# A change to a kernel

A Trainium2 kernel in raw Bass. Each change is traced through the code before it is run; then its result is given, and at the end why.

## The inputs

From the reference program:

~~~python
kernel_name = 'mk_perceiver_d1_seqx_r2_f9faf3'
~~~

The reference program's inputs, by name, type and shape:

~~~text
x: float32 [16, 64, 512]
ctx_1024: float32 [16, 512, 512]
L0_xattn_Wq: float32 [512, 1024]
L0_xattn_bq: float32 [1024]
L0_xattn_Wk: float32 [512, 1024]
L0_xattn_bk: float32 [1024]
L0_xattn_Wv: float32 [512, 1024]
L0_xattn_bv: float32 [1024]
L0_xattn_Wo: float32 [1024, 512]
L0_xattn_bo: float32 [512]
L0_xattn_ln_gamma: float32 [512]
L0_xattn_ln_beta: float32 [512]
L0_attn_Wq: float32 [512, 512]
L0_attn_bq: float32 [512]
L0_attn_Wk: float32 [512, 512]
L0_attn_bk: float32 [512]
L0_attn_Wv: float32 [512, 512]
L0_attn_bv: float32 [512]
L0_attn_Wo: float32 [512, 512]
L0_attn_bo: float32 [512]
L0_ffn_W1: float32 [8, 512, 2048]
L0_ffn_b1: float32 [8, 2048]
L0_ffn_W2: float32 [8, 2048, 512]
L0_ffn_b2: float32 [8, 512]
L0_ffn_Wr: float32 [512, 8]
L0_ffn_br: float32 [8]
~~~

## The kernel

This version passes the check below. Parts that the changes do not touch are left out, as marked.

~~~python
from contextlib import ExitStack
import numpy as np
import concourse.bass as bass
from concourse import mybir
F32 = mybir.dt.float32
F32R = mybir.dt.float32r
BF16 = mybir.dt.bfloat16
U32 = mybir.dt.uint32
I32 = mybir.dt.int32
ALU = mybir.AluOpType
ACT = mybir.ActivationFunctionType
AX = mybir.AxisListType.X
KB = 1024
P = 128
def perceiver_block(nc, a, out):
    B, TB, D = 16, 64, 512
    T = B * TB
    NT = T // P
    KD = D // P
# ... lines 20 to 25 left out
    E, HID = 8, 2048
# ... lines 27 to 30 left out
    with ExitStack() as stack:
        base = -(-nc.sbuf_base // 64) * 64
        def place(name, kb, shape, dt=F32):
            return nc.alloc_sbuf_tensor_at(name, shape, dt, offset=base + int(kb * KB))
        psum = stack.enter_context(nc.psum_tensor("psum", [P, 8, 512], F32))
        bank = [psum[:, i, :] for i in range(8)]
        small_at = [0]
        def small(name, shape, dt=F32):
# ... lines 39 to 45 stand in the diff
        bqc = small("bqc", [P, NJ])
        bqs = small("bqs", [P, NJ])
        bkc = small("bkc", [P, NJ])
        mv = small("mv", [P, NT, 2])
        rstd = small("rstd", [P, NT])
        nmr = small("nmr", [P, NT])
        bst = small("bst", [P, 4, 6])
        mv2 = small("mv2", [P, 4, 2])
        rstd2 = small("rstd2", [P, 4, 2])
        mhalf = small("mhalf", [P, 2])
        smn, ssum, srec = (small(n, [P, 3]) for n in ("smn", "ssum", "srec"))
# ... lines 57 to 73 stand in the diff
        Wv = [place(f"Wv{i}", c0 + 64 + 16 * i, [P, KD, HV], F32R) for i in range(2)]
        o = c0 + 108
        ctx = [[place(f"ctx{r}{i}", o + 16 * r + 8 * i, [P, KD, NKEY], F32R) for i in range(2)] for r in range(2)]
        xs = place("xs", o + 16, [P, NT, D])
        xnT = [place(f"xnT{i}", o + 32 + 16 * i, [P, KD, T], F32R) for i in range(2)]
        Wq = [place(f"Wq{i}", o + 64 + 16 * i, [P, KD, HV], F32R) for i in range(2)]
# ... lines 80 to 87 left out
        x1 = place("x1", c0 + 32, [P, NT, D])
        bob = place("bob", o + 80, [P, D])
        gab = place("gab", o + 82, [P, D])
        beb = place("beb", o + 84, [P, D])
        xr = [place(f"xr{r}", o + 86 + 2 * r, [P, D]) for r in range(2)]
        ya = [place(f"ya{r}", o + 90 + 2 * r, [P, D]) for r in range(2)]
        nxc = place("nxc", o + 94, [P, D])
        nxall = place("nxall", c0, [P, 2 * KD, T], F32R)
        Wa = [[place(f"Wa{w}{i}", o + 16 + 16 * w + 8 * i, [P, KD, D], F32R) for i in range(2)] for w in range(4)]
        s0 = c0 + 48
        absb = [place(f"absb{w}", s0 + 2 * w, [P, D]) for w in range(4)]
        cosb = place("cosb", s0 + 8, [P, D])
        sinb = place("sinb", s0 + 10, [P, D])
        wrp = place("wrp", s0 + 14, [P, KD, P])
        r0 = s0 + 16
        x2c = place("x2c", s0 + 20, [P, KD, P])
        qk = [place(f"qk{w}", s0 + 22 + 2 * w, [P, D]) for w in range(2)]
        rtmp = [place(f"rtmp{w}", s0 + 26 + 2 * w, [P, D]) for w in range(2)]
        vn = [place(f"vn{r}", s0 + 30 + 2 * r, [P, D]) for r in range(2)]
        qT2 = place("qT2", s0 + 34, [P, KD, P])
        kT2 = place("kT2", s0 + 36, [P, KD, P])
        P2 = [place(f"P2{r}", s0 + 38 + 2 * r, [P, 8, TB]) for r in range(2)]
        PT2 = [place(f"PT2{r}", s0 + 42 + 2 * r, [P, D]) for r in range(2)]
        s2 = o + 80
# ... lines 112 to 124 stand in the diff
        ys = xg
        slots = [(kb, kb + 4) for kb in ([o + 16 + 8 * i for i in range(6)] + [o, o + 8, s0, s0 + 28, s0 + 36])]
        slots += [(kb, kb + 4) for kb in (o + 64, o + 72, s0 + 8, s0 + 20)]
        slots.append((s0 + 44, c0 + 44))
        Wh = [[place(f"Wh{n}{i}", kb[i], [P, 1024], F32R) for i in range(2)] for n, kb in enumerate(slots)]
        e0 = o + 80
        gl = [place(f"gl{r}", e0 + 2 * r, [P, WIDE]) for r in range(2)]
        hs = [[place(f"hs{r}{i}", e0 + 4 + 4 * r + 2 * i, [P, WIDE], F32R) for i in range(2)] for r in range(3)]
        def sem(name):
            return stack.enter_context(nc.semaphore(name))
# ... lines 135 to 152 left out
        mhalf_set, ident_in, columns_in = sem("mhalf_set"), sem("ident_in"), sem("columns_in")
        x_loaded = [sem(f"x_loaded{h}") for h in range(4)]
        raw_loaded = [sem(f"raw_loaded{r}") for r in range(4)]
        split_hi = sem("split_hi")
        split_done = [sem(f"split_done{r}") for r in range(4)]
        x_stats, x_pow, x_normal, bq_scaled = sem("x_stats"), sem("x_pow"), sem("x_normal"), sem("bq_scaled")
        xnT_psum, xnT_hi, xnT_lo = sem("xnT_psum"), sem("xnT_hi"), sem("xnT_lo")
        q_psum, q_done, bv_in, qbd_zero = sem("q_psum"), sem("q_done"), sem("bv_in"), sem("qbd_zero")
        k_psum, k_hi, k_lo, v_psum, v_done = (sem(n) for n in ("k_psum", "k_hi", "k_lo", "v_psum", "v_done"))
        qbd_hi, qbd_lo = sem("qbd_hi"), sem("qbd_lo")
        s_psum, s_max, s_exp, s_recip, p_done = (sem(n) for n in ("s_psum", "s_max", "s_exp", "s_recip", "p_done"))
        pT_psum, pT_done, o_psum, o_done = (sem(n) for n in ("pT_psum", "pT_done", "o_psum", "o_done"))
        c_vectors_in = sem("c_vectors_in")
        xr_loaded = [sem(f"xr_loaded{r}") for r in range(2)]
        oT_hi, oT_lo, c_res, c_bias, c_beta = (sem(n) for n in ("oT_hi", "oT_lo", "c_res", "c_bias", "c_beta"))
        c_psum, c_sum, ya_stat, ya_pow, c_norm = (sem(n) for n in ("c_psum", "c_sum", "ya_stat", "ya_pow", "c_norm"))
        x1_done, x1_stat, x1_pow, x1_shift = (sem(n) for n in ("x1_done", "x1_stat", "x1_pow", "x1_shift"))
        nx_done, nxT_psum, nxT_hi, nxT_lo = (sem(n) for n in ("nx_done", "nxT_psum", "nxT_hi", "nxT_lo"))
        d_vectors_in, r_in, router_zero = (sem(n) for n in ("d_vectors_in", "r_in", "router_zero"))
        qkv_psum, qk_done, rope_sin, rope_cos, rope_done = (sem(n) for n in ("qkv_psum", "qk_done", "rope_sin", "rope_cos", "rope_done"))
        v2_done = sem("v2_done")
        qkT_psum, qT2_done, kT2_done = sem("qkT_psum"), sem("qT2_done"), sem("kT2_done")
# ... lines 175 to 188 stand in the diff
        out_wide = [sem(f"out_wide{q}") for q in range(2 * E)]
        LAG = 2
        def chunk_share(width, c):
            return {NARROW: (2, 2), MIDDLE: (2, 1, 1), WIDE: (1, 1, 1, 1)}[width][c]
        def turned_at(i):
            return {7: 0, 9: 1, 11: 2, 13: 3}.get(i)
# ... lines 195 to 201 stand in the diff
                dst = raw[r][:] if len(src.shape) == 2 else raw[r][:].rearrange("p (a b) -> p a b", a=src.shape[1])
                if raw_turn[n]:
                    sp.wait_ge(split_done[r], raw_turn[n])
                sp.dma_start(dst, src).then_inc(raw_loaded[r], 16)
            sp.dma_start(ident[:], a["ident"]).then_inc(ident_in, 16)
            for h in range(4):
                sp.dma_start(xs[:, 2 * h:2 * h + 2, :], x_in[:, 2 * h:2 * h + 2, :]).then_inc(x_loaded[h], 16)
                if h < 3:
                    fetch(L_WQ + h, a["Wq"][h * P:(h + 1) * P, :])
            for dst, name in ((bqc, "bq"), (bkc, "bk"), (b1c, "b1")):
                sp.dma_start(dst[:], a[name]).then_inc(columns_in, 16)
# ... lines 213 to 220 left out
            sp.wait_ge(q_psum, 2 * NJ)
            sp.dma_start(bvb[:], a["bv"].partition_broadcast(P)).then_inc(bv_in, 16)
            for b in range(B):
                if b:
                    fetch_ctx(b)
                sp.dma_start(lists[b * WIDE:(b + 1) * WIDE, :], a["spare_rows"]).then_inc(spares_in, 16)
            for c in range(4):
                fetch(L_WO + c, wo_in[:, 2 * c:2 * c + 2, :])
            sp.wait_ge(o_psum, NS)
            for dst, name in ((bob, "bo"), (gab, "gamma"), (beb, "beta")):
                sp.dma_start(dst[:], a[name].partition_broadcast(P)).then_inc(c_vectors_in, 16)
            def residual(t):
                if t >= 2:
                    sp.wait_ge(c_bias, t - 1)
                    sp.wait_ge(c_beta, t - 1)
                sp.dma_start(xr[t % 2][:], x_in[:, t, :]).then_inc(xr_loaded[t % 2], 16)
            residual(0)
            for t in range(NT):
                w, c = divmod(t, 2)
                src = a[("aWq", "aWk", "aWv", "aWo")[w]].rearrange("(k p) n -> p k n", p=P)
                fetch(L_WA + t, src[:, 2 * c:2 * c + 2, :])
                if t == 1:
                    for v in range(4):
                        sp.dma_start(absb[v][:], a[("abq", "abk", "abv", "abo")[v]].partition_broadcast(P)).then_inc(d_vectors_in, 16)
# ... lines 245 to 251 stand in the diff
                if t + 1 < NT:
                    residual(t + 1)
            for i in range(3):
                fetch(w_load(0, i), w12[0, i])
            for t in range(NT - 1):
                store_seed(sp, t)
            fetch(w_load(0, 3), w12[0, 3])
            store_seed(sp, NT - 1)
            for i in range(4, NI):
                if i == 13:
                    sp.wait_ge(out_seeded, SEEDS)
                    sp.wait_ge(e_norm, NT)
# ... lines 264 to 267 left out
            sp.wait_ge(count_done, 2)
# ... lines 269 to 273 left out
        def store_seed(sp, t):
            sp.wait_ge(x2_done, t + 1)
            sp.dma_start(out[t * P:(t + 1) * P, :], x1[:, t, :]).then_inc(out_seeded, 16)
            if t < CH:
                sp.dma_start(out[T + t * P:T + (t + 1) * P, :], x1[:, t, :]).then_inc(out_seeded, 16)
        SEEDS = 16 * (NT + CH)
        def tensor_program(pe):
            def products(dst, pairs):
                for n, (l, r) in enumerate(pairs):
                    mm = pe.matmul(dst, l, r, start=n == 0, stop=n == len(pairs) - 1)
                return mm
# ... lines 285 to 291 left out
            def x_turn(t):
# ... lines 293 to 297 left out
                transposes(bank[t % 2], [xs[:, t, k * P:(k + 1) * P] for k in range(KD)]).then_inc(xnT_psum, 1)
            def project_q(half, j):
# ... lines 300 to 308 left out
                products(bank[2 + n % 2], split_pairs([(Wq[0][:, k, js], Wq[1][:, k, js]) for k in range(KD)],
                                                      [(xnT[0][:, k, c], xnT[1][:, k, c]) for k in range(KD)])).then_inc(q_psum, 1)
# ... lines 311 to 318 left out
            def project_v(n):
# ... lines 320 to 331 left out
                products(bank[2 + n % 2], split_pairs([pair(ctx[b % 2], slice(None), k, ks) for k in range(KD)],
                                                      [pair(Wv, slice(None), k, cs) for k in range(KD)])).then_inc(v_psum, 1)
            def project_k(n):
# ... lines 335 to 340 left out
                products(bank[n % 2], split_pairs([pair(Wk, slice(None), k, js) for k in range(KD)],
                                                  [pair(ctx[b % 2], slice(None), k) for k in range(KD)])).then_inc(k_psum, 1)
# ... lines 343 to 391 left out
            def c_normal(t):
# ... lines 393 to 395 left out
                transposes(bank[2 + t % 2], [nxc[:, k * P:(k + 1) * P] for k in range(KD)]).then_inc(nxT_psum, 1)
            def project(t, w):
# ... lines 398 to 415 left out
                products(bank[w], split_pairs([(nxall[:, k, rows], nxall[:, KD + k, rows]) for k in range(KD)],
                                              [pair(Wa[w], slice(None), k) for k in range(KD)])).then_inc(qkv_psum, 1)
# ... lines 418 to 440 left out
            def d_out(t):
# ... lines 442 to 444 left out
                products(bank[1], split_pairs([pair(o2, slice(None), g) for g in range(4)],
                                              [pair(Wa[3], slice(None), g) for g in range(4)])).then_inc(d_psum, 1)
            def turn_x2(t):
                pe.wait_ge(e_norm, t + 1)
                if t:
                    pe.wait_ge(slot_step, 3 * t)
                transposes(bank[7], [nx2[t % 3][:, k * P:(k + 1) * P] for k in range(KD)]).then_inc(x2T_psum, 1)
            def logits(t):
                if t == 0:
                    pe.wait_ge(r_in, 32)
                pe.wait_ge(x2T_done, t + 1)
# ... lines 456 to 463 stand in the diff
            def turn_p(t, pair_of):
                flat = P2[pair_of][:].rearrange("p j k -> p (j k)")
                pe.wait_ge(p2_done, 2 * t + pair_of + 1)
                if pair_of == 0:
                    pe.wait_ge(qT2_done, t + 1)
# ... lines 469 to 521 left out
            def turn_rows(q, c):
                pe.wait_ge(rows_in[c], 16 * (q + 1))
                if q or c:
                    pe.wait_ge(xgT_lo, CH * q + c)
                else:
                    pe.wait_ge(count_done, 2)
                    pe.wait_ge(slot_step, 3 * NT)
                transposes(bank[7], [xg[c][:, k * P:(k + 1) * P] for k in range(KD)]).then_inc(xgT_psum, 1)
            def up(q, i, width):
                n = NI * q + i
                loaded(w_load(q, i))
                if i == 0:
                    pe.wait_ge(xgT_lo, CH * q + width // P)
# ... lines 535 to 540 left out
                products(bank[n % 3][:, 0:width],
                         split_pairs([(Wh[i][0][:, k * P:(k + 1) * P], Wh[i][1][:, k * P:(k + 1) * P]) for k in range(KD)],
                                     [(rows[0][:, k], rows[1][:, k]) for k in range(KD)])).then_inc(h_psum, 1)
            def down(q, i, width):
# ... lines 545 to 547 left out
                if i == 0 and q:
                    pe.wait_ge(y_done, CH * q)
# ... lines 550 to 582 left out
        def vector_program(v):
# ... lines 584 to 602 left out
            def xnT_low(t):
                src = bank[t % 2].rearrange("p (k q) -> p k q", k=KD)
                dst = [x[:, :, t * P:(t + 1) * P] for x in xnT]
# ... lines 606 to 630 left out
            def build_qbd(b):
                for h in range(2):
                    rows, cols = slice(64 * h, 64 * h + 64), slice(64 * h, 64 * h + 64)
                    v.wait_ge(qbd_hi, 2 * b + h + 1)
                    v.tensor_tensor(qbd[b % 2][1][rows, :, cols], QO[rows, :, b * TB:(b + 1) * TB], qbd[b % 2][0][rows, :, cols],
                                    ALU.subtract).then_inc(qbd_lo, 1)
            def evict_v(n):
# ... lines 638 to 644 left out
                v.tensor_tensor(V[u % 3][:, kt, :], bank[2 + n % 2], bvb[:, cs], ALU.add).then_inc(v_done, 1)
# ... lines 646 to 649 left out
            for n in range(NS + 1):
# ... lines 651 to 655 left out
                if n >= 1:
                    m, r = n - 1, (n - 1) % 3
                    v.wait_ge(s_psum, m + 1)
                    v.tensor_reduce(smn[:, r:r + 1], bank[4 + m % 2], AX, ALU.max, negate=True).then_inc(s_max, 1)
                    v.wait_ge(s_exp, m + 1)
                    v.reciprocal(srec[:, r:r + 1], ssum[:, r:r + 1]).then_inc(s_recip, 1)
                    v.wait_ge(s_recip, m + 1)
                    v.tensor_scalar(Pr[m % 2][:], Pr[m % 2][:], srec[:, r:r + 1], None, ALU.mult).then_inc(p_done, 1)
# ... lines 664 to 670 left out
            def row_stats(src, ring, done, n, reads):
# ... lines 672 to 677 left out
                v.tensor_scalar(r[:, 0:1], m[:, 1:2], EPS, None, ALU.add).then_inc(done, 1)
            def oT_low(t):
                rows = slice(t * P, (t + 1) * P)
                v.wait_ge(oT_hi, t + 1)
                v.tensor_tensor(oT[t % 2][1][:], QO[:, :, rows], oT[t % 2][0][:], ALU.subtract).then_inc(oT_lo, 1)
            def shift(ring, pow_done, n, done):
                m, r = mv2[:, ring, :], rstd2[:, ring, :]
                v.wait_ge(pow_done, n + 1)
                v.scalar_tensor_tensor(r[:, 1:2], m[:, 0:1], -1.0, r[:, 0:1], ALU.mult, ALU.mult).then_inc(done, 1)
            def c_scale(t):
                r = t % 2
                v.wait_ge(ya_pow, t + 1)
                v.scalar_tensor_tensor(ya[r][:], ya[r][:], mv2[:, r, 0:1], gab[:], ALU.subtract, ALU.mult).then_inc(c_norm, 1)
                v.wait_ge(c_norm, t + 1)
                v.wait_ge(c_beta, t + 1)
                v.scalar_tensor_tensor(x1[:, t, :], ya[r][:], rstd2[:, r, 0:1], x1[:, t, :], ALU.mult, ALU.add).then_inc(x1_done, 1)
# ... lines 694 to 696 left out
            def nxT_low(t):
                src, rows = bank[2 + t % 2].rearrange("p (k q) -> p k q", k=KD), slice(t * P, (t + 1) * P)
                v.wait_ge(nxT_hi, t + 1)
                v.tensor_tensor(nxall[:, KD:2 * KD, rows], src, nxall[:, 0:KD, rows], ALU.subtract).then_inc(nxT_lo, 1)
            def turning(x):
                return x.rearrange("p (h d) -> p h d", d=HD2)[:, :, 10:30]
            def d_bias(t, w):
                v.wait_ge(qkv_psum, 3 * t + w + 1)
                if t == 0 and w == 0:
                    v.wait_ge(d_vectors_in, 96)
                if t:
                    v.wait_ge(qkT_psum, 2 * (t - 1) + w + 1)
                v.tensor_tensor(qk[w][:], bank[w], absb[w][:], ALU.add).then_inc(qk_done, 1)
            def d_rope(t, w):
# ... lines 711 to 716 left out
                v.tensor_tensor(te[:, :, :, 0], xe[:, :, :, 1], se[:, :, :, 0], ALU.mult).then_inc(rope_sin, 1)
                v.tensor_tensor(te[:, :, :, 1], xe[:, :, :, 0], se[:, :, :, 1], ALU.mult).then_inc(rope_sin, 1)
                v.wait_ge(rope_sin, 2 * n + 2)
                v.tensor_tensor(q, q, turning(cosb[:]), ALU.mult).then_inc(rope_cos, 1)
                v.wait_ge(rope_cos, n + 1)
                v.tensor_tensor(q, q, x, ALU.add).then_inc(rope_done, 1)
            oT_low(0)
            for t in range(NT + 2):
# ... lines 725 to 732 left out
                if t < NT:
                    v.wait_ge(c_bias, t + 1)
                    v.wait_ge(c_psum, t + 1)
                    v.tensor_tensor(ya[t % 2][:], bank[t % 2], ya[t % 2][:], ALU.add).then_inc(c_sum, 1)
                    row_stats(ya[t % 2][:], t % 2, ya_stat, t, (c_sum, t + 1))
            def d_max(t, pair_of):
# ... lines 739 to 742 left out
                v.tensor_reduce(mx2[:, pair_of, :], bank[5 + pair_of].rearrange("p (j k) -> p j k", j=8), AX, ALU.max).then_inc(s2_max, 1)
                v.wait_ge(s2_max, 2 * n + 1)
                v.tensor_scalar(nm2[:, pair_of, :], mx2[:, pair_of, :], -SCALE2, None, ALU.mult).then_inc(s2_max, 1)
            def d_share(t, pair_of):
                n = 2 * t + pair_of
                v.wait_ge(s2_exp, n + 1)
                v.reciprocal(rc2[:, pair_of, :], sm2[:, pair_of, :]).then_inc(s2_recip, 1)
# ... lines 750 to 796 stand in the diff
            def d_out(t):
                ring = t % 2
                v.wait_ge(d_psum, t + 1)
                v.wait_ge(x1_bias, t + 1)
                v.tensor_tensor(x1[:, t, :], bank[1], x1[:, t, :], ALU.add).then_inc(x2_done, 1)
                if t >= 2:
                    v.wait_ge(e_norm, t - 1)
# ... lines 804 to 808 left out
                v.tensor_scalar(rstd2[:, ring, 0:1], mv2[:, ring, 1:2], EPS, None, ALU.add).then_inc(x2_stat, 1)
            def norm_x2(t):
                ring = t % 2
                v.wait_ge(x2_pow, t + 1)
                if t >= 3:
                    v.wait_ge(x2T_psum, t - 2)
                    v.wait_ge(rows_sent[t % 3], sent(t - 3))
                v.tensor_scalar(nx2[t % 3][:, 0:D], x1[:, t, :], mv2[:, ring, 0:1], rstd2[:, ring, 0:1], ALU.subtract, ALU.mult).then_inc(e_norm, 1)
            def o2_low(t):
# ... lines 818 to 820 left out
                v.tensor_tensor(lo, both, hi, ALU.subtract).then_inc(o2_lo, 1)
            def split_low(q, i):
                split_lo(w_load(q, i), Wh[i][1][:], Wh[i][0][:])
            for i in range(NT + 2):
# ... lines 825 to 842 left out
                if d_on(i, 0):
# ... lines 844 to 846 left out
                    v.tensor_tensor(vn[i % 2][:], bank[2], absb[2][:], ALU.add).then_inc(v2_done, 1)
# ... lines 848 to 861 left out
            v.tensor_reduce(count[:, E:E + 1], bank[7][:, 272:272 + E], AX, ALU.max).then_inc(count_done, 1)
            def rows_low(q, c):
                src = bank[7].rearrange("p (k z) -> p k z", k=KD)
                hi, lo = (x[:, :, c * P:(c + 1) * P] for x in xgT[q % 2])
                v.wait_ge(xgT_hi, CH * q + c + 1)
                v.tensor_tensor(lo, src, hi, ALU.subtract).then_inc(xgT_lo, 1)
            def weighted(q, width):
                v.wait_ge(y_psum, NI * (q + 1))
                done = CH * q
# ... lines 871 to 877 stand in the diff
                    n = NI * q + i
                    if i < NI:
                        hi, lo = (x[:, 0:width] for x in hs[n % 3])
                        v.wait_ge(gelu_done, n + 1)
                        if n >= 3:
                            v.wait_ge(y_psum, n - 2)
                        v.tensor_copy(hi, gl[n % 2][:, 0:width]).then_inc(h_hi, 1)
                        v.wait_ge(h_hi, n + 1)
                        v.tensor_tensor(lo, gl[n % 2][:, 0:width], hi, ALU.subtract).then_inc(h_lo, 1)
# ... lines 887 to 918 left out
        def scalar_program(s):
            def split_high(n, hi):
# ... lines 921 to 923 left out
                s.activation(hi, src, ACT.Copy).then_inc(split_hi, 1)
            def normal(h):
                for t in (2 * h, 2 * h + 1):
                    if t % 2 == 0:
                        s.wait_ge(x_stats, 6 * h + 6)
                    s.activation(xs[:, t, :], xs[:, t, :], ACT.Identity, bias=nmr[:, t:t + 1], scale=rstd[:, t:t + 1]).then_inc(x_normal, 1)
            def xnT_high(t):
                src = bank[t % 2].rearrange("p (k q) -> p k q", k=KD)
                s.wait_ge(xnT_psum, t + 1)
                s.activation(xnT[0][:, :, t * P:(t + 1) * P], src, ACT.Copy).then_inc(xnT_hi, 1)
# ... lines 934 to 962 left out
            def build_qbd(b):
                if b >= 2:
                    s.wait_ge(s_psum, NJ * (b - 1))
                for h in range(2):
                    rows, cols = slice(64 * h, 64 * h + 64), slice(64 * h, 64 * h + 64)
                    s.activation(qbd[b % 2][0][rows, :, cols], QO[rows, :, b * TB:(b + 1) * TB], ACT.Copy).then_inc(qbd_hi, 1)
# ... lines 969 to 971 left out
            for n in range(NS + 3):
                b, j = divmod(n, NJ)
                if n < NS:
# ... lines 975 to 982 left out
                    s.activation(kT[n % 2][0][:], bank[n % 2], ACT.Identity, bias=bkc[:, j:j + 1]).then_inc(k_hi, 1)
                if 0 <= n - 1 < NS:
# ... lines 985 to 988 left out
                    s.activation(Pr[m % 2][:], bank[4 + m % 2], ACT.Exp, bias=smn[:, r:r + 1], accum_out=ssum[:, r:r + 1]).then_inc(s_exp, 1)
                if n < NS and j == 2 and b + 1 < B:
                    build_qbd(b + 1)
                if n >= 6 and n % HALF == 2:
# ... lines 993 to 995 left out
                    s.activation(QO[:, HALF * half:HALF * (half + 1), bm * TB:(bm + 1) * TB], bank[7][:, 0:HALF * TB].rearrange("p (s q) -> p s q", s=HALF),
                                 ACT.Copy).then_inc(o_done, 1)
                if 0 <= n - 2 < NS:
# ... lines 999 to 1002 left out
                    s.activation(PT[m % HALF][:], bank[6], ACT.Copy).then_inc(pT_done, 1)
# ... lines 1004 to 1008 left out
            def oT_high(t):
# ... lines 1010 to 1014 left out
                s.activation(oT[t % 2][0][:], QO[:, :, t * P:(t + 1) * P], ACT.Copy).then_inc(oT_hi, 1)
            def residual(t):
# ... lines 1017 to 1020 left out
                s.activation(ya[r][:], xr[r][:], ACT.Identity, bias=nmr[:, t:t + 1], scale=rstd[:, t:t + 1]).then_inc(c_res, 1)
            def nx_normal(t):
# ... lines 1023 to 1026 left out
                s.activation(nxc[:], x1[:, t, :], ACT.Identity, bias=rstd2[:, ring, 1:2], scale=rstd2[:, ring, 0:1]).then_inc(nx_done, 1)
# ... lines 1028 to 1032 left out
                s.activation(nxall[:, 0:KD, t * P:(t + 1) * P], bank[2 + t % 2].rearrange("p (k q) -> p k q", k=KD), ACT.Copy).then_inc(nxT_hi, 1)
# ... lines 1034 to 1045 left out
            def slot_left(i):
# ... lines 1047 to 1054 left out
                    s.wait_ge(rope_done, 2 * NT)
                    s.wait_ge(s2_psum, 2 * NT)
                    s.wait_ge(o2_psum, NT)
                elif i == 10:
                    s.wait_ge(s2_psum, 2 * NT)
                    s.wait_ge(o2_psum, NT)
                elif i < 13:
                    s.wait_ge(d_psum, NT)
                elif i == 13:
                    s.wait_ge(rope_done, 2 * NT)
                    s.wait_ge(lg_psum, NT)
                elif i == 14:
                    s.wait_ge(rope_done, 2 * NT)
                    s.wait_ge(qkT_psum, 2 * NT)
                    s.wait_ge(lg_psum, NT)
                else:
                    s.wait_ge(o2_psum, NT)
                    s.wait_ge(out_seeded, SEEDS)
                    s.wait_ge(e_norm, NT)
# ... lines 1074 to 1076 left out
            def d_exp(t, pair_of):
# ... lines 1078 to 1082 left out
                for j in range(8):
                    act = s.activation(P2[pair_of][:, j, :], bank[5 + pair_of][:, j * TB:(j + 1) * TB], ACT.Exp, bias=nm2[:, pair_of, j:j + 1],
                                       scale=SCALE2, accum_out=sm2[:, pair_of, j:j + 1])
                act.then_inc(s2_exp, 1)
            def turned_p(t, pair_of):
# ... lines 1088 to 1090 left out
                s.activation(PT2[pair_of][:], bank[3 + pair_of], ACT.Copy).then_inc(p2T_done, 1)
            for i in range(NT + 2):
# ... lines 1093 to 1098 left out
                if d_on(i, 2):
                    t = i - 2
                    s.wait_ge(x2T_psum, t + 1)
                    if t:
                        s.wait_ge(lg_psum, t)
                    s.activation(x2c[:], bank[7].rearrange("p (k q) -> p k q", k=KD), ACT.Copy).then_inc(x2T_done, 1)
                if d_on(i, 1):
# ... lines 1106 to 1109 left out
                    s.activation(o2[0][:].rearrange("p g (b q) -> p g b q", b=2), psum[:, 0:2, 0:4 * TB].rearrange("p b (g q) -> p g b q", g=4),
                                 ACT.Copy).then_inc(o2_hi, 1)
# ... lines 1112 to 1115 left out
                    split_first(3)
                if d_on(i, 0):
                    s.wait_ge(qkT_psum, 2 * i + 1)
                    if i:
                        s.wait_ge(s2_psum, 2 * i)
                    s.activation(qT2[:], bank[3].rearrange("p (g q) -> p g q", g=4), ACT.Copy).then_inc(qT2_done, 1)
# ... lines 1122 to 1131 stand in the diff
                    s.wait_ge(h_psum, NI * (q - 1))
                elif c == 0:
                    s.wait_ge(qkv_psum, 3 * NT)
                s.wait_ge(xgT_psum, CH * q + c + 1)
                s.activation(xgT[q % 2][0][:, :, c * P:(c + 1) * P], src, ACT.Copy).then_inc(xgT_hi, 1)
            def split_next(q, i):
                if i >= 0:
# ... lines 1139 to 1152 stand in the diff
                    col = (q % E) * NI + i
                    s.wait_ge(h_psum, n + 1)
                    if n >= 2:
                        s.wait_ge(h_lo, n - 1)
                    s.activation(gl[n % 2][:, 0:width], bank[n % 3][:, 0:width], ACT.Gelu, bias=b1c[:, col:col + 1]).then_inc(gelu_done, 1)
                    if q == 0 and i < 3:
# ... lines 1159 to 1192 left out
        def gpsimd_program(g):
            def split_lo(n, lo, hi):
# ... lines 1195 to 1197 left out
                g.tensor_tensor(lo, src, hi, ALU.subtract).then_inc(split_done[r], 1)
# ... lines 1199 to 1220 left out
            def residual(t):
# ... lines 1222 to 1224 left out
                    g.wait_ge(c_vectors_in, 48)
                g.tensor_tensor(ya[r][:], ya[r][:], bob[:], ALU.add).then_inc(c_bias, 1)
                g.tensor_tensor(x1[:, t, :], xr[r][:], beb[:], ALU.add).then_inc(c_beta, 1)
            g.wait_ge(k_psum, NS)
            residual(0)
            for t in range(NT + 2):
                if t < NT:
                    w, c = divmod(t, 2)
                    split_lo(L_WA + t, Wa[w][1][:, 2 * c:2 * c + 2, :], Wa[w][0][:, 2 * c:2 * c + 2, :])
                if t == 1:
                    g.memset(wrp[:], 0.0).then_inc(router_zero, 1)
                if 0 <= t - 1 < NT:
                    power(rstd2[:, 2 + (t - 1) % 2, 0:1], x1_pow, x1_stat, 3 * (t - 1) + 3)
                if t + 1 < NT:
# ... lines 1239 to 1308 stand in the diff
                with g.If(rows_of[q] > NARROW):
                    with g.If(rows_of[q] > MIDDLE):
                        job(q, WIDE, q + 1 < E)
                    with g.Else():
                        job(q, MIDDLE, q + 1 < E)
# ... lines 1314 to 1325 left out
def rope_tables():
# ... lines 1327 to 1330 left out
    cos = np.ones((128, hd), np.float32)
    sin = np.zeros((128, hd), np.float32)
    inv = (np.float32(1.0) / np.float32(10000.0) ** (np.arange(dim // 2, dtype=np.float32) / np.float32(dim / 2.0))).astype(np.float32)
    for axis, ids in enumerate((f, rem // grid, rem % grid)):
        freq = ids.astype(np.float32)[:, None] * inv
        cos[:, axis * dim:(axis + 1) * dim] = np.concatenate([np.cos(freq), np.cos(freq)], -1)
        sin[:, axis * dim:(axis + 1) * dim] = np.concatenate([np.sin(freq), np.sin(freq)], -1)
    sin[:, 0::2] *= -1
# ... lines 1339 to 1351 stand in the diff
def kernel(**inputs):
    import concourse.bacc as bacc
    from concourse.bass_utils import run_bass_kernel_spmd
    g = {k: np.asarray(v) for k, v in inputs.items()}
    E, D, HID = g["L0_ffn_W1"].shape
    cols = lambda v: np.ascontiguousarray(v.reshape(-1, 128).T)
    cos, sin = rope_tables()
    w1 = g["L0_ffn_W1"].reshape(E, D // 128, 128, HID // 128, 128).transpose(0, 3, 2, 1, 4).reshape(E, HID // 128, 128, D)
    w2 = g["L0_ffn_W2"].reshape(E, HID // 128, 128, D)
# ... lines 1361 to 1381 left out
~~~

## The check

Each version is built for the chip and then run in the instruction-level simulator with its race detector on. The run must end, and the outputs must be finite and agree with the reference within bounds. A version can fail by a data race, a semaphore race, a deadlock, NaN or inf, wrong values, a read of memory that it has not written, or a refusal by the build. The simulator fills memory that was never written with NaN and refuses most reads of bytes that still belong to an earlier tile.

## Change 1, to the kernel above

~~~diff
--- before.py
+++ after.py
@@ -39,7 +39,7 @@
             kb = small_at[0]
             n = int(np.prod(shape[1:])) * (2 if dt == BF16 else 4)
             small_at[0] += -(-n // 32) / 32
-            assert small_at[0] <= 3.375
+            assert small_at[0] <= 3.625
             return place(name, kb, shape, dt)
         ident = small("ident", [P, P])
         b1c = small("b1c", [P, E * NI])
@@ -57,17 +57,15 @@
         mx2, nm2, sm2, rc2 = (small(n, [P, 2, 8]) for n in ("mx2", "nm2", "sm2", "rc2"))
         brb = small("brb", [P, E])
         rt = small("rt", [P, 6, E])
-        best = small("best", [P, E], U32)
-        gap, gap_exp, both_exp = (small(n, [P, 1]) for n in ("gap", "gap_exp", "both_exp"))
-        rank_of = small("rank_of", [P, 2])
-        slot = small("slot", [P, NT, 2], U32)
+        slot = small("slot", [P, NT, E], U32)
         count = small("count", [P, 16], I32)
-        expert_of, row_of = small("expert_of", [P, E]), small("row_of", [P, 1])
+        slot_from = small("slot_from", [P, E])
+        spare_slot, row_of = small("spare_slot", [P, 1]), small("row_of", [P, 1])
         before = small("before", [P, P], BF16)
         ones = small("ones", [P, P], BF16)
         maskb = small("maskb", [P, NT, E], BF16)
         maskc = small("maskc", [P, NT, E], BF16)
-        c0 = 3.375
+        c0 = 3.625
         QO = place("QO", c0, [P, NJ, T])
         raw = [place(f"raw{i}", c0 + 96 + 4 * i if i < 3 else c0 + 40, [P, 1024]) for i in range(4)]
         Wk = [place(f"Wk{i}", c0 + 32 + 16 * i, [P, KD, HV], F32R) for i in range(2)]
@@ -112,13 +110,14 @@
         o2 = [place(f"o2{i}", s2 + 10 + 2 * i, [P, 4, P], F32R) for i in range(2)]
         NARROW, MIDDLE, WIDE = 256, 384, 512
         CH = WIDE // P
-        SLOTS, ROW, META = E * T, D + 8, 5
+        SLOTS, ROW, META = E * T + P, D + 1 + E, 1 + E
         lists = nc.dram_tensor("expert_rows", (SLOTS, ROW), F32).ap()
         nx2 = [place(f"nx2{r}", o + 80 + 2.0625 * r, [P, ROW]) for r in range(3)]
         meta = small("meta", [P, 2, CH, META])
-        share = small("share", [P, 2, CH, 2])
-        weight = small("weight", [P, 2, CH])
-        row_at = small("row_at", [P, 2, CH], U32)
+        def weight(q, c):
+            return meta[:, q % 2, c, 1 + q % E:2 + q % E]
+        def row_at(q, c):
+            return meta[:, q % 2, c, 0:1].bitcast(U32)
         b2b = [place(f"b2b{r}", r0 + 2 * r, [P, D]) for r in range(2)]
         xgT = [[place(f"xgT{r}{i}", c0 + 16 * r + 8 * i, [P, KD, WIDE], F32R) for i in range(2)] for r in range(2)]
         xg = [place(f"xg{c}", c0 + 32 + 2 * c, [P, D]) for c in range(CH)]
@@ -175,14 +174,15 @@
         s2_psum, s2_max, s2_exp, s2_recip, p2_done = (sem(n) for n in ("s2_psum", "s2_max", "s2_exp", "s2_recip", "p2_done"))
         p2T_psum, p2T_done, o2_psum, o2_hi, o2_lo = (sem(n) for n in ("p2T_psum", "p2T_done", "o2_psum", "o2_hi", "o2_lo"))
         x1_bias, d_psum, x2_done, x2_stat, x2_pow = (sem(n) for n in ("x1_bias", "d_psum", "x2_done", "x2_stat", "x2_pow"))
-        e_norm, pad_zero, x2T_psum, x2T_done, lg_psum = (sem(n) for n in ("e_norm", "pad_zero", "x2T_psum", "x2T_done", "lg_psum"))
-        route_step, route_exp, seen, rank_psum, rank_done, slot_step = (sem(n) for n in ("route_step", "route_exp", "seen", "rank_psum", "rank_done", "slot_step"))
+        e_norm, x2T_psum, x2T_done, lg_psum = (sem(n) for n in ("e_norm", "x2T_psum", "x2T_done", "lg_psum"))
+        route_step, route_exp, seen, rank_psum, slot_step = (sem(n) for n in ("route_step", "route_exp", "seen", "rank_psum", "slot_step"))
         rows_sent = [sem(f"rows_sent{r}") for r in range(3)]
+        first_sent = sem("first_sent")
         out_seeded = sem("out_seeded")
         spares_in, e_in, count_psum, count_done = sem("spares_in"), sem("e_in"), sem("count_psum"), sem("count_done")
         rows_in = [sem(f"rows_in{c}") for c in range(CH)]
         meta_in, b2_in = ([sem(f"{n}{r}") for r in range(2)] for n in ("meta_in", "b2_in"))
-        weight_step, ys_bias = sem("weight_step"), sem("ys_bias")
+        ys_bias = sem("ys_bias")
         xgT_psum, xgT_hi, xgT_lo = sem("xgT_psum"), sem("xgT_hi"), sem("xgT_lo")
         h_psum, gelu_done, h_hi, h_lo = sem("h_psum"), sem("gelu_done"), sem("h_hi"), sem("h_lo")
         y_psum, y_done, out_added, scattered = sem("y_psum"), sem("y_done"), sem("out_added"), sem("scattered")
@@ -195,7 +195,7 @@
         def d_on(i, k):
             return 0 <= i - k < NT
         def sent(t):
-            return 32 * (t // 3 + 1)
+            return 16 * E * (t // 3 + 1) - (16 if t == NT - 1 else 0)
         def sync_program(sp):
             def fetch(n, src):
                 r = raw_of[n]
@@ -245,7 +245,7 @@
                     sp.dma_start(cosb[:], a["cos"]).then_inc(d_vectors_in, 16)
                     sp.dma_start(sinb[:], a["sin"]).then_inc(d_vectors_in, 16)
                     sp.dma_start(brb[:], a["br"].partition_broadcast(P)).then_inc(r_in, 16)
-                    for dst, name in ((before, "before"), (ones, "ones"), (expert_of, "expert_of"), (row_of, "row_of")):
+                    for dst, name in ((before, "before"), (ones, "ones"), (slot_from, "slot_from"), (spare_slot, "spare_slot"), (row_of, "row_of")):
                         sp.dma_start(dst[:], a[name]).then_inc(e_in, 16)
                     sp.wait_ge(router_zero, 1)
                     sp.dma_start(wrp[:, :, 0:E], a["Wr"].rearrange("(k p) e -> p k e", p=P)).then_inc(r_in, 16)
@@ -456,8 +456,8 @@
                 products(bank[7][:, 0:P], [(x2c[:, k, :], wrp[:, k, :]) for k in range(KD)]).then_inc(lg_psum, 1)
             def rank(t):
                 if t == 0:
-                    pe.wait_ge(e_in, 64)
-                pe.wait_ge(route_step, 11 * t + 8)
+                    pe.wait_ge(e_in, 80)
+                pe.wait_ge(route_step, 9 * t + 4)
                 pe.wait_ge(seen, t + 1)
                 pe.matmul(bank[7][:, 256:256 + E], before[:], maskb[:, t, :], start=True, stop=False)
                 pe.matmul(bank[7][:, 256:256 + E], ones[:], maskc[:, t, :], start=False, stop=True).then_inc(rank_psum, 1)
@@ -750,47 +750,42 @@
                 v.wait_ge(s2_recip, n + 1)
                 v.tensor_tensor(P2[pair_of][:], P2[pair_of][:], wide(rc2[:, pair_of, :]), ALU.mult).then_inc(p2_done, 1)
             def route(t):
-                lg, top, chosen = rt[:, 0, :], rt[:, 1, :], rt[:, 2:4, :]
+                lg, top, ex, sm = (rt[:, i, :] for i in range(4))
                 tail = nx2[t % 3][:, D:D + META]
-                first = 11 * t
+                first = 9 * t
                 v.wait_ge(lg_psum, t + 1)
                 if t:
                     v.wait_ge(route_step, first)
-                    v.wait_ge(slot_step, 3 * t)
                 else:
                     v.wait_ge(r_in, 32)
-                    v.wait_ge(e_in, 64)
-                    v.wait_ge(pad_zero, 3)
+                    v.wait_ge(e_in, 80)
                 v.tensor_tensor(lg, bank[7][:, 0:E], brb[:], ALU.add).then_inc(route_step, 1)
                 v.wait_ge(route_step, first + 1)
                 v.max(top, lg).then_inc(route_step, 1)
                 v.wait_ge(route_step, first + 2)
-                v.tensor_tensor(gap[:], top[:, 1:2], top[:, 0:1], ALU.subtract).then_inc(route_step, 1)
-                v.max_index(best[:], top, lg).then_inc(route_step, 1)
+                v.tensor_scalar(sm[:, 0:1], top[:, 0:1], -1.0, None, ALU.mult).then_inc(route_step, 1)
+                v.tensor_scalar(maskb[:, t, :], lg, top[:, 1:2], None, ALU.is_ge).then_inc(route_step, 1)
+                v.tensor_scalar(tail[:, 0:1].bitcast(U32), row_of[:], float(t * P), None, ALU.add).then_inc(route_step, 1)
+                v.wait_ge(route_exp, t + 1)
                 v.wait_ge(route_step, first + 4)
-                v.tensor_copy(tail[:, 1:3], best[:, 0:2]).then_inc(route_step, 1)
-                v.wait_ge(route_step, first + 5)
-                for k in range(2):
-                    v.tensor_scalar(chosen[:, k, :], expert_of[:], tail[:, 1 + k:2 + k], None, ALU.is_equal).then_inc(route_step, 1)
+                v.tensor_tensor(ex, ex, maskb[:, t, :], ALU.mult).then_inc(route_step, 1)
+                v.wait_ge(route_step, first + 6)
+                v.tensor_reduce(sm[:, 1:2], ex, AX, ALU.add).then_inc(route_step, 1)
                 v.wait_ge(route_step, first + 7)
-                v.tensor_tensor(maskb[:, t, :], chosen[:, 0, :], chosen[:, 1, :], ALU.add).then_inc(route_step, 1)
-                v.tensor_scalar(tail[:, 0:1], row_of[:], float(t * P), None, ALU.add).then_inc(route_step, 1)
-                v.wait_ge(route_exp, t + 1)
-                v.tensor_scalar(both_exp[:], gap_exp[:], 1.0, None, ALU.add).then_inc(route_step, 1)
-                v.wait_ge(route_step, first + 10)
-                v.reciprocal(tail[:, 3:4], both_exp[:]).then_inc(route_step, 1)
+                v.reciprocal(sm[:, 2:3], sm[:, 1:2]).then_inc(route_step, 1)
+                v.wait_ge(route_step, first + 8)
+                v.tensor_scalar(tail[:, 1:META], ex, sm[:, 2:3], None, ALU.mult).then_inc(route_step, 1)
             def list_rows(t):
-                chosen, picked = rt[:, 2:4, :], rt[:, 4:6, :]
-                tail = nx2[t % 3][:, D:D + META]
+                place_of = rt[:, 4, :]
                 first = 3 * t
-                v.wait_ge(route_step, 11 * t + 11)
-                v.tensor_tensor(tail[:, 4:5], gap_exp[:], tail[:, 3:4], ALU.mult).then_inc(slot_step, 1)
                 v.wait_ge(rank_psum, t + 1)
-                v.tensor_tensor(picked, chosen, bank[7][:, 256:256 + E].unsqueeze(1).to_broadcast([P, 2, E]), ALU.mult).then_inc(slot_step, 1)
+                if t:
+                    v.wait_ge(slot_step, first)
+                v.tensor_tensor(place_of, bank[7][:, 256:256 + E], slot_from[:], ALU.add).then_inc(slot_step, 1)
+                v.wait_ge(slot_step, first + 1)
+                v.tensor_tensor(place_of, place_of, maskb[:, t, :], ALU.mult).then_inc(slot_step, 1)
                 v.wait_ge(slot_step, first + 2)
-                v.tensor_reduce(rank_of[:], picked, AX, ALU.add).then_inc(rank_done, 1)
-                v.wait_ge(rank_done, t + 1)
-                v.scalar_tensor_tensor(slot[:, t, :], tail[:, 1:3], float(T), rank_of[:], ALU.mult, ALU.add).then_inc(slot_step, 1)
+                v.tensor_scalar(slot[:, t, :], place_of, spare_slot[:], None, ALU.add).then_inc(slot_step, 1)
                 if t + 1 < NT:
                     v.wait_ge(seen, t + 1)
                     v.tensor_tensor(maskc[:, t + 1, :], maskc[:, t, :], maskb[:, t, :], ALU.add).then_inc(seen, 1)
@@ -871,7 +866,7 @@
                 for c in range(width // P):
                     done += chunk_share(width, c)
                     v.wait_ge(ys_bias, done)
-                    v.scalar_tensor_tensor(ys[c][:], bank[3 + c], weight[:, q % 2, c:c + 1], ys[c][:], ALU.mult, ALU.add
+                    v.scalar_tensor_tensor(ys[c][:], bank[3 + c], weight(q, c), ys[c][:], ALU.mult, ALU.add
                                            ).then_inc(y_done, chunk_share(width, c))
             def job(q, width, more):
                 for i in range(NI + LAG + 1):
@@ -1122,10 +1117,8 @@
                     s.wait_ge(qkT_psum, 2 * i + 2)
                     s.activation(kT2[:], bank[4].rearrange("p (g q) -> p g q", g=4), ACT.Copy).then_inc(kT2_done, 1)
                 if d_on(i, 2):
-                    s.wait_ge(route_step, 11 * (i - 2) + 3)
-                    if i > 2:
-                        s.wait_ge(slot_step, 3 * (i - 3) + 1)
-                    s.activation(gap_exp[:], gap[:], ACT.Exp).then_inc(route_exp, 1)
+                    s.wait_ge(route_step, 9 * (i - 2) + 3)
+                    s.activation(rt[:, 2, :], rt[:, 0, :], ACT.Exp, bias=rt[:, 3, 0:1]).then_inc(route_exp, 1)
             def rows_high(q, c):
                 src = bank[7].rearrange("p (k z) -> p k z", k=KD)
                 if c == 0 and q >= 2:
@@ -1139,14 +1132,14 @@
                     s.wait_ge(y_psum, NI * (q - 1) + i + 1)
                     split_high(w_load(q, i), Wh[i][0][:])
             def weighted_bias(q, width, more):
-                s.wait_ge(weight_step, 4 * (q + 1))
+                s.wait_ge(meta_in[q % 2], 16 * (q // 2 + 1))
                 s.wait_ge(b2_in[q % 2], 16 * (q // 2 + 1))
                 if more:
                     s.wait_ge(xgT_psum, CH * (q + 2))
                 else:
                     s.wait_ge(scattered, q)
                 for c in range(width // P):
-                    s.activation(ys[c][:], b2b[q % 2][:], ACT.Copy, scale=weight[:, q % 2, c:c + 1]).then_inc(ys_bias, chunk_share(width, c))
+                    s.activation(ys[c][:], b2b[q % 2][:], ACT.Copy, scale=weight(q, c)).then_inc(ys_bias, chunk_share(width, c))
             def job(q, width, more):
                 for i in range(NI):
                     n = NI * q + i
@@ -1239,70 +1232,61 @@
                     residual(t + 1)
                 if t < NT:
                     power(rstd2[:, t % 2, 0:1], ya_pow, ya_stat, 3 * t + 3)
+            def send_row(t, e_, sent_on):
+                g.indirect_dma_start(lists, bass.IndirectOffsetOnAxis(slot[:, t, e_:e_ + 1], 0), nx2[t % 3][:], None).then_inc(sent_on, 16)
             def send_rows(t):
                 g.wait_ge(slot_step, 3 * t + 3)
                 if t == 0:
                     g.wait_ge(spares_in, 16 * B)
-                for k in range(2):
-                    g.indirect_dma_start(lists, bass.IndirectOffsetOnAxis(slot[:, t, k:k + 1], 0), nx2[t % 3][:], None
-                                         ).then_inc(rows_sent[t % 3], 16)
+                for e_ in range(E):
+                    send_row(t, e_, rows_sent[t % 3])
             g.wait_ge(x1_done, NT)
             g.memset(maskc[:, 0, :], 0.0).then_inc(seen, 1)
-            for x in nx2:
-                g.memset(x[:, D + META:ROW], 0.0).then_inc(pad_zero, 1)
             for i in range(NT + 2):
-                if i == NT + 1:
-                    send_rows(NT - 2)
                 if d_on(i, 2):
                     power(rstd2[:, (i - 2) % 2, 0:1], x2_pow, x2_stat, 3 * (i - 2) + 3)
-                if d_on(i, 3) and i < NT + 1:
+                if d_on(i, 3):
                     send_rows(i - 3)
                 if d_on(i, 0):
                     if i == 0:
                         g.wait_ge(nxT_lo, NT)
                         g.wait_ge(d_vectors_in, 96)
                     g.tensor_tensor(x1[:, i, :], x1[:, i, :], absb[3][:], ALU.add).then_inc(x1_bias, 1)
-            send_rows(NT - 1)
             def fetch_rows(q):
                 e_, first = q % E, CH * (q // E)
                 at = e_ * T + first * P
                 if q == 0:
-                    for t in range(NT - 3, NT):
+                    for t in range(NT - 3, NT - 1):
                         g.wait_ge(rows_sent[t % 3], sent(t))
+                    g.wait_ge(first_sent, 16)
                     g.wait_ge(out_seeded, SEEDS)
                     g.wait_ge(e_norm, NT)
                 else:
+                    g.wait_ge(rows_sent[(NT - 1) % 3], sent(NT - 1))
                     g.wait_ge(xgT_psum, CH * q)
                 for c in range(CH):
                     g.dma_start(xg[c][:], lists[at + c * P:at + (c + 1) * P, 0:D]).then_inc(rows_in[c], 16)
                 g.dma_start(meta[:, q % 2, :, :], lists[at:at + WIDE, D:D + META].rearrange("(c p) m -> p c m", p=P)).then_inc(meta_in[q % 2], 16)
                 g.dma_start(b2b[q % 2][:], a["b2"][e_].partition_broadcast(P)).then_inc(b2_in[q % 2], 16)
-            def take_weights(q):
-                m, part, first = meta[:, q % 2, :, :], share[:, q % 2, :, :], 4 * q
-                g.wait_ge(meta_in[q % 2], 16 * (q // 2 + 1))
-                g.tensor_scalar(part, m[:, :, 1:3], float(q % E), None, ALU.is_equal).then_inc(weight_step, 1)
-                g.wait_ge(weight_step, first + 1)
-                g.tensor_tensor(part, part, m[:, :, 3:5], ALU.mult).then_inc(weight_step, 1)
-                g.wait_ge(weight_step, first + 2)
-                g.tensor_tensor(weight[:, q % 2, :], part[:, :, 0], part[:, :, 1], ALU.add).then_inc(weight_step, 1)
-                g.tensor_copy(row_at[:, q % 2, :], m[:, :, 0]).then_inc(weight_step, 1)
             def job(q, width, more):
                 if more:
                     fetch_rows(q + 1)
-                take_weights(q)
+                g.wait_ge(meta_in[q % 2], 16 * (q // 2 + 1))
                 done = CH * q
                 for c in range(width // P):
                     done += chunk_share(width, c)
                     g.wait_ge(y_done, done)
-                    if c == 0:
-                        g.wait_ge(weight_step, 4 * q + 4)
-                    g.indirect_dma_start(out, bass.IndirectOffsetOnAxis(row_at[:, q % 2, c:c + 1], 0), ys[c][:], None, compute_op=ALU.add
+                    g.indirect_dma_start(out, bass.IndirectOffsetOnAxis(row_at(q, c), 0), ys[c][:], None, compute_op=ALU.add
                                          ).then_inc(out_added if c < 2 else out_wide[q], 16)
                 g.wait_ge(out_added, 32 * (q + 1))
                 if width > NARROW:
                     g.wait_ge(out_wide[q], 16 * (width // P - 2))
                 g.sem_inc(scattered, 1)
+            g.wait_ge(slot_step, 3 * NT)
+            send_row(NT - 1, 0, first_sent)
             fetch_rows(0)
+            for e_ in range(1, E):
+                send_row(NT - 1, e_, rows_sent[(NT - 1) % 3])
             g.wait_ge(count_done, 2)
             rows_of = [g.value_load(count[0:1, e_:e_ + 1], min_val=0, max_val=T) for e_ in range(E + 1)]
             for q in range(E):
@@ -1339,13 +1323,14 @@
     return np.tile(cos, (1, 16)), np.tile(sin, (1, 16))
 def routing_tables():
     bf16 = mybir.dt.np(BF16)
-    spare_rows = np.zeros((512, 520), np.float32)
-    spare_rows[:, 512] = 1024 + np.arange(512)
-    spare_rows[:, 513:515] = -1
+    spare_rows = np.zeros((512, 521), np.float32)
+    spare_rows[:, 512] = (1024 + np.arange(512, dtype=np.uint32)).view(np.float32)
+    spare_slot = 8 * 1024 + np.arange(128, dtype=np.float32)[:, None]
     return {
         "before": np.triu(np.ones((128, 128)), 1).astype(bf16),
         "ones": np.ones((128, 128), bf16),
-        "expert_of": np.broadcast_to(np.arange(8, dtype=np.float32), (128, 8)),
+        "slot_from": 1024 * np.arange(8, dtype=np.float32) - spare_slot,
+        "spare_slot": spare_slot,
         "row_of": np.arange(128, dtype=np.float32)[:, None],
         "spare_rows": spare_rows,
     }
~~~

### Trace

1. The diff, hunk by hunk.
- Small-area limit and `c0` go from 3.375 to 3.625 KiB.
- `best`, `gap*`, `rank_of`, `expert_of` go; `slot` becomes [P,8,8]; `slot_from` and `spare_slot` are new.
- `lists` grows to 8320 rows of 521 words; `meta` has 9 words; `weight` and `row_at` become views of `meta`.
- Semaphores: `pad_zero`, `rank_done`, `weight_step` go; `first_sent` is new; `sent(t)` counts 8 sends per tile, less one for tile 7.
- `e_in` becomes 80. `rank` waits `9*t+4`.
- `route` has 9 steps on `rt`, `maskb` and the tail of `nx2`; `list_rows` has 3 steps.
- Scalar `Exp` runs on `rt[:,0,:]`; `weighted_bias` waits `meta_in`.
- GpSimd sends 8 scatters per tile; seven of tile 7's scatters move behind `fetch_rows(0)`.
- Host tables change.

2. Does the small area fit? QO's 32 KiB gives NJ = 8. In bytes: ident and b1c 1024; three columns 96; mv 64; rstd, nmr 64; bst 96; mv2, rstd2, mhalf 96; smn, ssum, srec 96; the four [2,8] buffers 256; brb 32; rt 192; total 2016. Then slot 256, count 64, three vectors 96, before and ones 512, masks 256, meta 288: 3488. The limit is 3712. The top shown is `Wq1`, ending at c0+204 = 207.625 KiB = 212608 bytes above base. The Trainium skill (SBUF) gives about 208 KiB usable, leaving about 200 bytes. The exact `sbuf_base` is not printed; nothing shown exceeds the limit.

3. Do the `nx2` rows overlap each other? A row is 521*4 = 2084 bytes and the stride is 2112. They do not. The padding memset is not needed, since `norm_x2` writes 0:512 and `route` writes 512 and 513:521, the whole row.

4. Do the `route` counts match? Step 1 logits, 2 max, 3 negated max, 4 maskb, 5 row number, 6 masked exp, 7 sum, 8 reciprocal, 9 weights: nine. Scalar waits `9*t+3`, so its bias `rt[:,3,0:1]` is written. Vector waits `route_exp` t+1 before step 6. PE's `9*t+4` covers maskb. For t = 1, step 1 waits 9, so `rt` is free before the next `Exp`. The max is subtracted, so exp is at most 1 and the sum at least 1. The counts close.

5. Is the slot arithmetic right? A selected entry gives rank + 1024e - (8192+p) + (8192+p) = rank + 1024e, all exact below 2^24. An unselected entry gives 0 + 8192 + p, in range of 8320 rows. For token p in a tile, six of eight entries are unselected, so six entries all equal 8192+p.

6. `e_in`: five loads of 16 are 80, matching both waits. `spare_rows` is [512,521], the new ROW. The row number is stored as uint32 bits and read back through `bitcast(U32)`, with DMA copies only in between. Words 1..8 hold the eight experts' weights, zero for unselected experts, and `weight(q,c)` takes `1+q%E`. The spare rows' weights are zero. Values agree.

7. Are the `meta` views safe for double buffering? `fetch_rows(q+1)` is issued after GpSimd's job q-1 waited `y_done`, `out_added` and, above `NARROW`, `out_wide`, so the weight and offset readers of that half have ended. `weighted_bias` waits `meta_in`, and vector gets it through `ys_bias`. Closed.

8. Do the send counts match? `rows_sent[0]` gets tiles 0, 3, 6: 384 = `sent(6)`. `rows_sent[2]` gets tiles 2, 5: 256 = `sent(5)`. `rows_sent[1]` gets tiles 1, 4 and seven of tile 7: 256+112 = 368 = `sent(7)`. No wait is out of reach.

9. Does anything order two sends of one tile? `send_rows(0)` loops `send_row(t, e_, rows_sent[t % 3])` for e_ = 0..7 with no wait between. By step 5 each token row appears in six of these as destination row 8192+p. So at least two in-flight scatters write `lists[8192+p]`. The DMA page of the Trainium skill says two DMAs on the same queue or engine are not ordered, and only a completion semaphore orders them. Tiles 0 and 1 also use different semaphores, `rows_sent[0]` and `[1]`, and write the same spare rows with different data; no wait for tile 0's sends stands before tile 1's sends. The old code sent each token to two distinct places, with no shared row. This is an unordered write-write pair in DRAM. The spare rows at 8192 and above are never fetched, so the values do not suffer, but the accesses conflict.

10. Is `nx2[1]` still being read when it is reused? Tile 7 uses `nx2[7 % 3]` = `nx2[1]`, at o+82.0625 KiB, bytes 84032 to 86116 above o. `gl[1]` is at e0+2 = o+82 KiB, bytes 83968 to 86016. `hs[0][0]` starts at o+84 KiB = 86016. So `gl[1]` covers nearly the whole row, and `hs[0][0]` its last 100 bytes. Before the change, `fetch_rows(0)` waited `sent(7)`, so `rows_in`, and thus all FFN work, followed those reads.

11. After the change, `fetch_rows(0)` waits `range(NT - 3, NT - 1)`, that is tiles 5 and 6, plus `first_sent`. It then loads the rows, and only afterwards are the sends for e_ = 1..7 issued, each reading all of `nx2[1]`. The next wait on `rows_sent[1]` is in `fetch_rows(1)`, in GpSimd's job 0. The path to the overwriter is rows_in, transpose, `xgT_hi`, `xgT_lo`, `up(0,0)`, `gelu_done`, then `v.tensor_copy(hi, gl[0])` into `hs[0][0]`; its waits are `gelu_done` 1 only. For n = 1 the Gelu writes `gl[1]` after `h_psum` 2, with no `h_lo` wait since n < 2. `turn_rows` waits `rows_in`, `count_done` and `slot_step`; none follows the sends. Lines 535 to 540 in `up` are left out; no printed wait closes this. So seven DMA reads run unordered against ScalarE and VectorE writes.

12. Does `fetch_rows(0)` read `lists` rows that the late sends write? It reads rows 0..511, expert 0. The late sends go to 1024e and above or to spare rows, so real addresses are disjoint. The e_ = 0 send has been waited on. By addresses it closes.

13. Does the send read `tail[:,1:META]` after step 9 has written it? The old wait `11*t+11` is gone, but `slot_step` 3t+3 comes from later vector instructions, and the PSUM page of the Trainium skill calls the VectorE queue strict FIFO. Completion order itself is not spelled out there, so this is a minor doubt.

14. Forecast: routing values, counts and space hold up. Two order faults remain. The first met is at tile 0: overlapping scatters to `lists[8192+p]`, on every schedule. The second is `nx2[1]` against `gl[1]` and `hs[0][0]` at the start of expert 0. Both are data races, and a detector that passed over the dead spare rows would still face the SBUF pair. A pass would need both to be hidden from it.

Verdict before the run: it fails with a data race (chance of passing: 17 in 100).

### Result

The version failed with a data race.

~~~text
RaceCondition: Single-core race (core 0)
WRITE(expert_rows) without proper synchronization with prior op WRITE(expert_rows) that updates rows_sent0 to 16, but this WRITE only waited on rows_sent0 >= 0. Both are SDMA packets (numbered per (queue, engine) ring, over the whole run, in the order their producers registered them): prior is packet #0 on SWDGE queue 0 (qPoolDynamic) engine 0; current is packet #1 on SWDGE queue 0 (qPoolDynamic) engine 0: same ring (engine 0), but no packet from #0 up to (not including) #1 carries DMB or WB, and a bit on the later packet itself orders nothing before it. Remedy: DMB or WB on the earlier packet [cut]
Prior Instruction I-34509 :  PL DMACopy out=[dt.float32@expert_rows_set:[[521, 8320], [1, 521]]] in=[dt.float32@nx20_161_set:[[521, 128], [1, 521]], dt.uint32@slot_70_set:[[64, 128], [1, 1]], R[Pool_last_index_34507]] queue=qPoolDynamic mode=Copy oob_is_err=True cce_op=AluOpType.bypass single_packet=False ant_dge_precooked=False  update:S[rows_sent0]+=16
Current Instruction I-34512 :  PL DMACopy out=[dt.float32@expert_rows_set:[[521, 8320], [1, 521]]] in=[dt.float32@nx20_161_set:[[521, 128], [1, 521]], dt.uint32@slot_70_set+1:[[64, 128], [1, 1]], R[Pool_last_index_34510]] queue=qPoolDynamic mode=Copy oob_is_err=True cce_op=AluOpType.bypass single_packet=False ant_dge_precooked=False  update:S[rows_sent0]+=16
~~~

## Trying a fix

Step 9: I-34509 and I-34512 are `send_row(0, 0, ...)` and `send_row(0, 1, ...)`, offsets `slot_70_set` and `+1`, colliding on rows 8192+p. Each tile and expert needs its own spare rows. Steps 10, 11 and 13 name two more missing orders, also mended.

~~~diff
--- before.py
+++ after.py
@@ -61,5 +61,5 @@
         count = small("count", [P, 16], I32)
         slot_from = small("slot_from", [P, E])
-        spare_slot, row_of = small("spare_slot", [P, 1]), small("row_of", [P, 1])
+        spare_slot, row_of = small("spare_slot", [P, E]), small("row_of", [P, 1])
         before = small("before", [P, P], BF16)
         ones = small("ones", [P, P], BF16)
@@ -111,5 +111,5 @@
         NARROW, MIDDLE, WIDE = 256, 384, 512
         CH = WIDE // P
-        SLOTS, ROW, META = E * T + P, D + 1 + E, 1 + E
+        SLOTS, ROW, META = 2 * E * T, D + 1 + E, 1 + E
         lists = nc.dram_tensor("expert_rows", (SLOTS, ROW), F32).ap()
         nx2 = [place(f"nx2{r}", o + 80 + 2.0625 * r, [P, ROW]) for r in range(3)]
@@ -778,13 +778,14 @@
             def list_rows(t):
                 place_of = rt[:, 4, :]
+                v.wait_ge(route_step, 9 * t + 9)
                 first = 3 * t
                 v.wait_ge(rank_psum, t + 1)
                 if t:
                     v.wait_ge(slot_step, first)
-                v.tensor_tensor(place_of, bank[7][:, 256:256 + E], slot_from[:], ALU.add).then_inc(slot_step, 1)
+                v.scalar_tensor_tensor(place_of, bank[7][:, 256:256 + E], float(-T * t), slot_from[:], ALU.add, ALU.add).then_inc(slot_step, 1)
                 v.wait_ge(slot_step, first + 1)
                 v.tensor_tensor(place_of, place_of, maskb[:, t, :], ALU.mult).then_inc(slot_step, 1)
                 v.wait_ge(slot_step, first + 2)
-                v.tensor_scalar(slot[:, t, :], place_of, spare_slot[:], None, ALU.add).then_inc(slot_step, 1)
+                v.scalar_tensor_tensor(slot[:, t, :], place_of, float(T * t), spare_slot[:], ALU.add, ALU.add).then_inc(slot_step, 1)
                 if t + 1 < NT:
                     v.wait_ge(seen, t + 1)
@@ -1145,4 +1146,6 @@
                     n = NI * q + i
                     col = (q % E) * NI + i
+                    if n == 0:
+                        s.wait_ge(rows_sent[(NT - 1) % 3], sent(NT - 1))
                     s.wait_ge(h_psum, n + 1)
                     if n >= 2:
@@ -1326,5 +1329,5 @@
     spare_rows = np.zeros((512, 521), np.float32)
     spare_rows[:, 512] = (1024 + np.arange(512, dtype=np.uint32)).view(np.float32)
-    spare_slot = 8 * 1024 + np.arange(128, dtype=np.float32)[:, None]
+    spare_slot = 8 * 1024 + 128 * np.arange(8, dtype=np.float32)[None, :] + np.arange(128, dtype=np.float32)[:, None]
     return {
         "before": np.triu(np.ones((128, 128)), 1).astype(bf16),
~~~

Unselected entries now land on 8192 + 1024t + 128e + p, all distinct and below 16384; selected ones still give 1024e + rank. Each small vector keeps its 32 bytes. Before Gelu 0 ScalarE waits for 368 on `rows_sent[1]`, which protects `gl[1]`, and `hs[0][0]` through `gelu_done`; GpSimd reaches those sends without needing Gelu, so no cycle forms. Risks are the doubled `lists` and an order hidden in left-out lines. Chance of passing: 77 in 100.

The patched version passed the check.

The pass confirms the spare-row cure; nothing was run on a chip. The wait for `gl[1]` was not tested alone. "Each tile and expert needs its own spare rows" is too strong: three sets of spare rows, one for each `t % 3` and each with its own rows per expert, would do, since `norm_x2` waits `rows_sent[t % 3]` for the sends of tile t - 3. Step 13 names "a minor doubt", not a missing order; that wait may be more than needed. Given up: about twice the rows in `lists`, and Gelu 0 overlapping the late sends.

## Why change 1 failed

The rule is the one that step 9 takes from the Trainium skill's DMA page: within one ring a write is not ordered after an earlier write. Before the change, `slot` held only rank plus `T` times a chosen expert, two distinct rows per token, so unwaited sends never met.

A chip's results would not suffer from the reported pair: `fetch_rows` reads only rows below 8192. That follows from the code.

The trace in hindsight. The trace's forecast was right, and step 9 decided it.

Step 11's second fault, late tile 7 sends reading `nx2[1]` under `gl[1]` and `hs[0][0]`, was not reported and was not run alone; it rests partly on the left-out lines in `up`. The patched version leaves the buffers where they are and puts a wait on `rows_sent[(NT - 1) % 3]` before Gelu 0. `gelu_done` carries that order on to the write of `hs[0][0]`.

Step 13's doubt was settled by a wait rather than by a test: `list_rows` now waits for `9 * t + 9` before its first operation.

To carry over. When unwanted scatter entries are sent to a dump row, compute the destination rows of every pair of DMAs in flight together: rows that nobody reads still need distinct addresses or a completion wait. When DMAs are moved behind a later phase, list what reuses their source buffer.
